# A change to a kernel

A Trainium2 kernel in raw Bass. Each change is traced through the code before it is run; then its result is given, and at the end why.

## The inputs

The reference program's inputs, by name, type and shape:

~~~text
x: float32 [64, 64, 256]
ctx_512: float32 [64, 64, 64]
L0_attn_Wq: float32 [16, 256, 16]
L0_attn_bq: float32 [16, 16]
L0_attn_Wk: float32 [4, 256, 16]
L0_attn_bk: float32 [4, 16]
L0_attn_Wv: float32 [4, 256, 16]
L0_attn_bv: float32 [4, 16]
L0_xattn_Wc: float32 [256, 256]
L0_xattn_bc: float32 [256]
L0_ffn_gate_weight: float32 [64, 256]
L0_ffn_Wg: float32 [64, 176, 256]
L0_ffn_Wu: float32 [64, 176, 256]
L0_ffn_Wd: float32 [64, 256, 176]
L0_ffn_Sg: float32 [352, 256]
L0_ffn_Su: float32 [352, 256]
L0_ffn_Sd: float32 [256, 352]
~~~

## The kernel

This version passes the check below. Parts that the changes do not touch are left out, as marked.

~~~python
import concourse.bass as bass
from concourse import mybir
from contextlib import ExitStack
F32 = mybir.dt.float32
BF16 = mybir.dt.bfloat16
I32 = mybir.dt.int32
U32 = mybir.dt.uint32
ALU = mybir.AluOpType
ACT = mybir.ActivationFunctionType
AX = mybir.AxisListType
B, S, E = 64, 64, 256
H, G, D = 16, 4, 16
NT = B * S // 128
GT = 4
NG = NT // GT
GB = 2 * GT
TOK = 128 * GT
HH = H // 2
HQ = H // 4
ZROW = (B * S + 96) * E // (128 * NG)
NZ = 262
FIRST, LAST = -12, 2 * NT + 10
# ... lines 23 to 32 left out
EB = 8
NOKEY = float(2 ** 20)
def due(value):
    return not isinstance(value, int) or value > 0
def ready(eng, value):
    return value if isinstance(value, int) else eng.to_reg(value)
def first(i):
    return isinstance(i, int) and i == 0
def before(i):
    return None if first(i) else i - 1
def unrolled(body, n):
    for i in range(n):
        body(i, i < n - 1)
def steps(eng, body, apart=1, n=NG):
    for i in range(apart):
        body(i, True)
    with eng.Fori(apart, n - 1) as i:
        body(i, True)
    body(n - 1, False)
class Ring:
    def __init__(self, uses):
        self.uses = uses
        self.at = {name: j for j, (name, _) in enumerate(uses)}
    def bank(self, name):
        return self.at[name] % NR
    def filled(self, name):
        return self.at[name] + 1
    def saved(self, name):
        j = self.at[name]
        who = self.uses[j][1]
        return who, sum(w == who for _, w in self.uses[:j + 1])
    def emptied(self, name):
# ... lines 65 to 72 stand in the diff
    return NG <= g < 2 * NG
def crossed(m):
    return NT <= m < 2 * NT
def routed(g):
    return NG <= g < 2 * NG
def ring_uses():
    uses = []
    for m in range(FIRST, LAST):
        if crossed(m - 2):
            uses.append((("OT", m - 2), "act"))
        if 0 <= m < 2 * NT:
            uses += [(("TP0", m), "act"), (("TP1", m), "act")]
        if crossed(m - 2):
            uses.append((("WC", m - 2), "dve"))
        if m % 4 == 1:
            if is_self((m + 7) // 4):
                uses.append((("XT0", (m + 7) // 4), "act"))
            if is_self((m + 3) // 4):
                uses.append((("Q1", (m + 3) // 4), "act"))
            if is_cross((m + 3) // 4):
                uses.append((("XT1", (m + 3) // 4), "act"))
            if routed((m - 9) // 4):
                uses.append((("LT", (m - 9) // 4), "dve"))
            if routed((m - 13) // 4):
                uses.append((("WP", (m - 13) // 4), "dve"))
        elif m % 4 == 2:
            if is_self((m + 6) // 4):
                uses.append((("XT1", (m + 6) // 4), "act"))
            if is_self((m + 2) // 4):
                uses.append((("VT", (m + 2) // 4), "act"))
        elif m % 4 == 3:
            if 0 <= (m + 5) // 4 < 2 * NG:
# ... lines 105 to 115 left out
def attention_phase(nc, ctx, mem, w):
    def sem(name):
        return ctx.enter_context(nc.semaphore(f"a_{name}"))
    X, ident, ident_bf, mask, half_pow, zeros = (mem[k] for k in ("X", "ident", "ident_bf", "mask", "half_pow", "zeros"))
    xh, xhT, qT, kT, kbd, vT, vbd, ET, E_, mx, mv, st, rstd, nmr, rc, att, oT = (
        mem[k] for k in ("xh", "xhT", "qT", "kT", "kbd", "vT", "vbd", "ET", "E", "mx", "amv", "ast", "arstd", "nmr",
                         "rc", "att", "oT"))
    Sc, O, banks = mem["Sc"], mem["O"], mem["ring"]
    xnT, WK, gate, desc, logT, lg, m4, r4, sc, gs, gs2, g8, gm, tmp, tmp2, t8, wa, rmv, rst, rrstd, rnmr = (
        mem[k] for k in ("xnT", "WK", "gate", "desc", "logT", "lg", "m4", "r4", "sc", "gs", "gs2", "g8", "gm", "tmp",
# ... lines 126 to 140 left out
    s_sc = sem("scores")
    s_mx = sem("score_max")
    s_sub = sem("score_shift")
    s_exp = sem("exp")
    s_pv = sem("pv")
# ... lines 146 to 156 left out
    s_rrs = sem("route_rstd")
    s_xn = sem("route_ln_out")
    s_row = [sem(f"rows_stored{k}") for k in range(2)]
    s_wst = [sem(f"weights_stored{k}") for k in range(2)]
    s_kept = sem("kept_scores")
    s_scaled = sem("scaled_scores")
    s_m4 = sem("logit_max")
    s_ex = sem("logit_exp")
    s_sm = sem("softmax_step")
    s_g8 = sem("groups_sorted")
    s_gm = sem("group_step")
    s_t8 = sem("experts_sorted")
    s_te = sem("experts_step")
    s_wa = sem("weights")
    s_wk = sem("weights_t_saved")
    saver = {"act": s_act, "dve": s_dve}
    ring = Ring(ring_uses())
    KDMA = 16 * H
    def bank(name):
        return banks[ring.bank(name)]
    def saved(name):
        who, count = ring.saved(name)
        return saver[who], count
    def emptied(name):
        who, count = ring.emptied(name)
        return saver[who], count
    with nc.Block() as block:
        @block.sync
        def _(sp):
            def block_keys(g):
                if is_self(g):
                    sp.wait_ge(s_k, g + 1)
# ... lines 189 to 195 stand in the diff
                        sp.dma_start(kbd[g % 2][D * h:D * (h + 1), c, :, h % HQ, :],
                                     kT[src:src + D, :].rearrange("p (b k) -> p b k", k=S)).then_inc(s_kbd, 16)
            def zero_rows(q):
                for y in w["sums"]:
                    sp.dma_start(y.rearrange("r e -> (r e)").rearrange("(q p a b) -> q p a b", q=NG, p=128, b=NZ)[q],
                                 zeros[:, 0:NZ].unsqueeze(1).to_broadcast([128, ZROW // NZ, NZ])).then_inc(s_zd, 16)
            def late_inputs():
                sp.dma_start(w["wc_sb"][:], w["wc"].rearrange("(c p) n -> p c n", p=128)).then_inc(s_ctx, 16)
                sp.dma_start(w["bc_sb"][:], w["bc"].partition_broadcast(128)).then_inc(s_ctx, 16)
                sp.dma_start(gate[:], w["gate"].rearrange("(c p) n -> p c n", p=128)).then_inc(s_ctx, 16)
            ctx_rows = w["ctx"].rearrange("(g n p) e -> g p n e", p=128, n=GT)
            ctx_keys = w["ctx"].rearrange("(g b k) e -> g k b e", k=S, b=GB)
            def load_ctx(i):
                if i >= 2:
                    sp.wait_ge(s_vb, 2 * (i - 1))
                sp.dma_start(w["ctxA"][:, i % 2], ctx_rows[i]).then_inc(s_c2[i % 2], 16)
                for h in range(2):
                    sp.dma_start(w["ctx2"][64 * h:64 * (h + 1), i % 2], ctx_keys[i]).then_inc(s_c2[i % 2], 16)
            rows = w["rows"][0:NT * 128, :].rearrange("(g t p) e -> g p t e", p=128, t=GT)
            def store_rows(g):
                sp.wait_ge(s_xn, GT * (g - NG + 1))
                sp.dma_start(rows[g - NG, :, :, 0:E], xhT[:, g % 2].rearrange("p c (a e) -> p (c a) e", e=E)).then_inc(s_row[g % 2], 16)
            def store_weights(g):
                sp.wait_ge(s_wa, g - NG + 1)
                sp.dma_start(rows[g - NG, :, :, E:E + NE], wa[:, g % 2, :, 0:NE]).then_inc(s_wst[g % 2], 16)
            x_rows = w["x"].rearrange("(n p) e -> p n e", p=128)
            for g in range(1, NG):
                sp.dma_start(X[:, g * GT:(g + 1) * GT, :], x_rows[:, g * GT:(g + 1) * GT, :]).then_inc(s_x, 16)
            for g in range(2 * NG):
                if g == 1:
                    sp.wait_ge(s_clr, 1)
                if routed(g - 3):
# ... lines 228 to 233 left out
                if g == 1:
                    late_inputs()
                    sp.dma_start(w["rows"][NT * 128:, :], zeros[0:CAP, 0:E + NE]).then_inc(s_zd, 16)
# ... lines 237 to 248 left out
        def _(pe):
# ... lines 250 to 253 left out
            def xt(g, v):
                out = empty_bank((f"XT{v}", g))
                for t in (0, 1):
                    pe.wait_ge(s_xh, 4 * g + 2 * v + t + 1)
                    for c in range(2):
                        last = nc.tensor.transpose(out[:, 256 * t + 128 * c:256 * t + 128 * (c + 1)],
                                                   xh[:, 2 * v + t, 128 * c:128 * (c + 1)], ident[:])
                last.then_inc(s_fill, 1)
            def project(name, weight, g):
                out = empty_bank(name)
                pe.wait_ge(*saved(("XT1", g)))
                for c in range(2):
                    last = nc.tensor.matmul(out[:], weight(c), xhT[:, g % 2, c, :], start=c == 0, stop=c == 1)
                last.then_inc(s_fill, 1)
            def keys(g):
                if is_self(g):
                    project(("K", g), lambda c: w["wkv_sb"][:, c, :], g)
                else:
                    out = empty_bank(("K", g))
                    if g == NG:
                        pe.wait_ge(s_ctx, 16 * 3)
                    pe.wait_ge(s_c2[g % 2], 48 * ((g - NG) // 2 + 1))
                    for u in range(2):
                        last = nc.tensor.transpose(out[:, 128 * u:128 * (u + 1)],
                                                   w["ctxA"][:, g % 2, 2 * u:2 * u + 2, :].rearrange("p t e -> p (t e)"),
                                                   ident[:])
                    last.then_inc(s_fill, 1)
            def queries(g, c):
                project((f"Q{c}", g), lambda e: w["wq_sb"][:, e, 128 * c:128 * (c + 1)], g)
            def values_t(g):
                out = empty_bank(("VT", g))
                pe.wait_ge(*saved(("K", g)))
                for b in range(GB):
# ... lines 287 to 313 stand in the diff
                for v in range(2):
                    out = empty_bank((f"TP{v}", m))
                    for j in range(4):
                        at = 512 * v + 128 * j
                        last = nc.tensor.transpose(out[:, 128 * j:128 * (j + 1)], E_[:, m % 2, at:at + 128], ident[:])
                    last.then_inc(s_fill, 1)
            def pv(m):
                g, t = m // GT, m % GT
                if t == 0:
                    if is_cross(g):
                        pe.wait_ge(s_vb, 2 * (g - NG + 1))
                    else:
                        pe.wait_ge(*saved(("VT", g)))
                pe.wait_ge(*saved(("TP1", m)))
                if m >= 1:
                    pe.wait_ge(s_att, m)
                for j in range(H // 2):
                    pair = pair_of(j)
                    for b in range(2):
                        last = nc.tensor.matmul(
                            O[64 * b:64 * (b + 1), 2 * VW * pair:2 * VW * (pair + 1)],
                            ET[:, m % 2, j, 64 * b:64 * (b + 1)],
                            vbd[:, g % 2, 2 * t + b, pair // 2].rearrange("p a v -> p (a v)"), start=True, stop=True)
                last.then_inc(s_pv, 1)
            def out_t(m):
                out = empty_bank(("OT", m))
                pe.wait_ge(s_att, m + 1)
                for c in range(2):
                    last = nc.tensor.transpose(out[:, 128 * c:128 * (c + 1)],
                                               att[:, m % 2, 128 * c:128 * (c + 1)], ident[:])
                last.then_inc(s_fill, 1)
            def wc(m):
                out = empty_bank(("WC", m))
                pe.wait_ge(*saved(("OT", m)))
                for c in range(2):
                    last = nc.tensor.matmul(out[:, 0:E], oT[:, m % 2, c, :], w["wc_sb"][:, c, :],
                                            start=c == 0, stop=c == 1)
                last.then_inc(s_fill, 1)
            def xn_t(g):
                for c in range(2):
                    out = empty_bank((f"XN{c}", g))
                    for t in range(GT):
                        if c == 0:
                            pe.wait_ge(s_xn, GT * (g - NG) + t + 1)
                        last = nc.tensor.transpose(out[:, 128 * t:128 * (t + 1)],
                                                   xhT[:, g % 2, t // 2, 256 * (t % 2) + 128 * c:256 * (t % 2) + 128 * (c + 1)],
                                                   ident[:])
                    last.then_inc(s_fill, 1)
            def logits(g):
                out = empty_bank(("LP", g))
                pe.wait_ge(*saved(("XN1", g)))
                for c in range(2):
                    last = nc.tensor.matmul(out[0:NE, :], gate[:, c, :], xnT[:, c, TOK * (g - NG):TOK * (g - NG + 1)],
                                            start=c == 0, stop=c == 1)
                last.then_inc(s_fill, 1)
            def logits_t(g):
                out = empty_bank(("LT", g))
                pe.wait_ge(*saved(("LP", g)))
                for t in range(GT):
                    last = nc.tensor.transpose(out[:, NE * t:NE * (t + 1)], logT[:, 128 * t:128 * (t + 1)],
                                               ident[0:NE, 0:NE])
                last.then_inc(s_fill, 1)
            def weights_t(g):
                out = empty_bank(("WP", g))
                pe.wait_ge(s_wa, g - NG + 1)
                for t in range(GT):
                    last = nc.tensor.transpose(out[:, 128 * t:128 * (t + 1)], wa[:, g % 2, t, :], ident[:])
# ... lines 381 to 388 stand in the diff
                    probs_t(m)
                if crossed(m - 2):
                    wc(m - 2)
                if m % 4 == 1:
                    if is_self((m + 7) // 4):
                        xt((m + 7) // 4, 0)
                    if is_self((m + 3) // 4):
                        queries((m + 3) // 4, 1)
                    if is_cross((m + 3) // 4):
                        xt((m + 3) // 4, 1)
                    if routed((m - 9) // 4):
                        logits_t((m - 9) // 4)
                    if routed((m - 13) // 4):
                        weights_t((m - 13) // 4)
                elif m % 4 == 2:
                    if is_self((m + 6) // 4):
                        xt((m + 6) // 4, 1)
                    if is_self((m + 2) // 4):
                        values_t((m + 2) // 4)
                elif m % 4 == 3:
                    if 0 <= (m + 5) // 4 < 2 * NG:
                        keys((m + 5) // 4)
                    if routed((m - 7) // 4):
                        xn_t((m - 7) // 4)
                else:
                    if is_self((m + 4) // 4):
                        queries((m + 4) // 4, 0)
                    if is_cross((m + 4) // 4):
# ... lines 417 to 424 stand in the diff
                act.wait_ge(s_rs, g + 1)
                if g >= 1:
                    act.wait_ge(s_fill, ring.filled((f"XT{t // 2}", g - 1)))
                nc.scalar.activation(xh[:, t, :], X[:, GT * (g % NG) + t, :], ACT.Identity,
                                     bias=nmr[:, g % 2, t:t + 1], scale=rstd[:, g % 2, t:t + 1]).then_inc(s_xh, 1)
            def xt(g, v):
                name = (f"XT{v}", g)
                act.wait_ge(s_fill, ring.filled(name))
                src = bank(name)[:].rearrange("p (t c q) -> p c t q", t=2, c=2)
                cols = slice(256 * v, 256 * (v + 1))
                if is_cross(g):
                    if v == 0:
                        act.wait_ge(s_sc, 4 * (g - 1))
                    nc.scalar.activation(qT[:, g % 2, :, cols].rearrange("p c (t q) -> p c t q", t=2), src,
                                         ACT.Identity, scale=SCALE).then_inc(s_act, 1)
                else:
                    nc.scalar.copy(xhT[:, g % 2, :, cols].rearrange("p c (t q) -> p c t q", t=2), src).then_inc(s_act, 1)
            def keys(g):
                name = ("K", g)
                act.wait_ge(s_fill, ring.filled(name))
                if g >= 1:
                    act.wait_ge(s_kbd, KDMA * g)
                src = bank(name)
                if is_cross(g):
                    for t in (0, 1):
                        last = nc.scalar.copy(kT[:].rearrange("p (u t q) -> p u t q", u=2, t=2)[:, :, t, :],
                                              src[64 * t:64 * (t + 1), 0:256].rearrange("p (u q) -> p u q", u=2))
                    last.then_inc(s_act, 1)
                else:
                    nc.scalar.activation(kT[:], src[0:64, :], ACT.Identity,
                                         bias=w["bkv_sb"][0:64, :]).then_inc(s_k, 1)
                    if g == 0:
                        first_keys()
                    src = src[64:128, :].rearrange("p (b k) -> p b k", k=S)
                    nc.scalar.activation(vT[64:128], src.unsqueeze(2).to_broadcast([64, GB, 2, S]),
                                         ACT.Identity, bias=w["bkv_sb"][64:128, :]).then_inc(s_act, 1)
            def queries(g, c):
                if c == 0 and g >= 2:
                    act.wait_ge(s_sc, 4 * (g - 1))
                name = (f"Q{c}", g)
                act.wait_ge(s_fill, ring.filled(name))
                nc.scalar.activation(qT[:, g % 2, c, :], bank(name)[:], ACT.Identity,
                                     scale=SCALE, bias=w["bqs_sb"][:, c:c + 1]).then_inc(s_act, 1)
            def values(g):
                name = ("VT", g)
                act.wait_ge(s_fill, ring.filled(name))
                if g == 0:
                    act.wait_ge(s_clr, 4)
                if g >= 2:
                    act.wait_ge(s_pv, 4 * (g - 1))
                for h in range(2):
                    rows = slice(64 * h, 64 * (h + 1))
                    last = nc.scalar.copy(vbd[rows, g % 2, :, :, h, 0:D],
                                          bank(name)[rows, :].rearrange("p (b g d) -> p b g d", g=G, d=D))
                last.then_inc(s_act, 1)
            def out_t(m):
                name = ("OT", m)
                act.wait_ge(s_fill, ring.filled(name))
                nc.scalar.copy(oT[:, m % 2].rearrange("p c q -> p (c q)"), bank(name)[:, 0:E]).then_inc(s_act, 1)
            def probs(m):
                if m >= 2:
                    act.wait_ge(s_pv, m - 1)
                for v in range(2):
                    name = (f"TP{v}", m)
                    act.wait_ge(s_fill, ring.filled(name))
                    nc.scalar.copy(ET[:, m % 2, 4 * v:4 * v + 4].rearrange("p j q -> p (j q)"),
                                   bank(name)[:]).then_inc(s_act, 1)
            def route_norm(g):
                act.wait_ge(s_rrs, g - NG + 1)
                if g >= NG + 2:
                    act.wait_ge(s_row[g % 2], 16 * ((g - NG) // 2))
                    act.wait_ge(s_fill, ring.filled(("XN1", g - 2)))
                else:
                    act.wait_ge(s_fill, ring.filled(("Q1", g - 2 if g - 2 < NG else NG - 1)))
                for t in range(GT):
                    nc.scalar.activation(xhT[:, g % 2, t // 2, 256 * (t % 2):256 * (t % 2 + 1)],
                                         X[:, GT * (g - NG) + t, :], ACT.Identity,
# ... lines 502 to 520 left out
            def exp(m):
                act.wait_ge(s_sub, m + 1)
                nc.scalar.activation(E_[:, m % 2, :], E_[:, m % 2, :], ACT.Exp).then_inc(s_exp, 1)
            def first_keys():
                act.wait_ge(s_k, 1)
                for h in range(HH):
                    src = 16 * (2 + h // HQ)
                    act.dma_start(kbd[0][D * h:D * (h + 1), 1, :, h % HQ, :],
                                  kT[src:src + D, :].rearrange("p (b k) -> p b k", k=S)).then_inc(s_kbd, 16)
# ... lines 530 to 532 left out
            for m in range(FIRST, LAST):
                if crossed(m - 2):
                    out_t(m - 2)
                if 0 <= m < 2 * NT:
# ... lines 537 to 562 left out
                if 0 <= m + 1 < 2 * NT:
                    exp(m + 1)
                if m % 4 == 1:
                    if is_self((m + 3) // 4):
                        queries((m + 3) // 4, 1)
                    if is_cross((m + 3) // 4):
                        xt((m + 3) // 4, 1)
                    if routed((m - 13) // 4):
                        weights_t((m - 13) // 4)
                elif m % 4 == 2:
                    if is_self((m + 2) // 4):
                        values((m + 2) // 4)
                elif m % 4 == 3:
                    if routed((m - 7) // 4):
                        xn_t((m - 7) // 4)
                else:
                    if is_self((m + 4) // 4):
                        queries((m + 4) // 4, 0)
                    if is_cross((m + 4) // 4):
                        xt((m + 4) // 4, 0)
                    if routed((m - 8) // 4):
                        logits((m - 8) // 4)
        @block.vector
        def _(dve):
            def stats(g, t):
                if g == 0 and t == 0:
                    dve.wait_ge(s_x0, 16)
                if g == 1 and t == 0:
                    dve.wait_ge(s_x, n_x)
                if is_cross(g) and t == 0:
                    dve.wait_ge(s_res, 4 * (g - NG) + 4)
                nc.vector.bn_stats(st[:, t, :], X[:, GT * (g % NG) + t, :]).then_inc(s_st, 1)
            def meanvar(g, t):
                if t == 0 and g >= 2:
                    dve.wait_ge(s_rs, g - 1)
# ... lines 598 to 611 stand in the diff
                o = O[:, 0:H * VW].rearrange("p (h v) -> p h v", v=VW)
                nc.vector.reciprocal(rc[:, m % 2, :], o[:, :, D]).then_inc(s_rc, 1)
            def output(m):
                o = O[:, 0:H * VW].rearrange("p (h v) -> p h v", v=VW)
                if crossed(m - 2):
                    dve.wait_ge(s_fill, ring.filled(("OT", m - 2)))
                elif m >= 2:
                    dve.wait_ge(s_res, m - 1)
                dve.wait_ge(s_rc, m + 1)
                nc.vector.tensor_tensor(att[:, m % 2, :].rearrange("p (h d) -> p h d", d=D), o[:, :, 0:D],
                                        rc[:, m % 2, :].unsqueeze(2).to_broadcast([128, H, D]),
                                        ALU.mult).then_inc(s_att, 1)
            def wc(m):
                name = ("WC", m)
                dve.wait_ge(s_fill, ring.filled(name))
                if m % GT == 0:
                    dve.wait_ge(s_b, m // GT - NG + 1)
                nc.vector.tensor_tensor(X[:, m - NT, :], bank(name)[:, 0:E], X[:, m - NT, :], ALU.add).then_inc(s_dve, 1)
            def route_stats(m):
                n = m - NT
                dve.wait_ge(s_dve, ring.saved(("WC", m))[1])
                nc.vector.bn_stats(rst[:, n % GT, :], X[:, n, :]).then_inc(s_rst, 1)
            def route_meanvar(m):
                n = m - NT
                if n % GT == 0 and n >= 2 * GT:
                    dve.wait_ge(s_rrs, n // GT - 1)
                dve.wait_ge(s_rst, n + 1)
                nc.vector.bn_aggr(rmv[:, n // GT % 2, n % GT, :], rst[:, n % GT, :]).then_inc(s_rmv, 1)
            def logits(g):
                i, name = g - NG, ("LT", g)
                dve.wait_ge(s_fill, ring.filled(name))
                lt = bank(name)[:, 0:GT * NE].rearrange("p (t e) -> p t e", e=NE)
                nc.vector.reduce_max(m4[:], lt, AX.X).then_inc(s_m4, 1)
                dve.wait_ge(s_m4, i + 1)
                nc.vector.tensor_tensor(lg[:], lt, m4[:].unsqueeze(2).to_broadcast([128, GT, NE]),
                                        ALU.subtract).then_inc(s_dve, 1)
            def groups(g):
# ... lines 649 to 652 left out
                nc.vector.reduce_sum(r4[:], lg[:], AX.X).then_inc(s_sm, 1)
                nc.vector.reduce_max(gs[:], lg[:].rearrange("p t (g e) -> p (t g) e", e=NE // NGRP),
                                     AX.X).then_inc(s_sm, 1)
# ... lines 656 to 691 left out
            for m in range(FIRST, LAST):
                if 0 <= m + 1 < 2 * NT:
# ... lines 694 to 703 left out
                if 0 <= m - 1 < 2 * NT:
# ... lines 705 to 707 left out
                if 0 <= m - 1 < 2 * NT:
# ... lines 709 to 724 left out
        def _(pool):
# ... lines 726 to 750 left out
            def keep(g):
                i = g - NG
                pool.wait_ge(s_gm, 5 * (i + 1))
                nc.gpsimd.tensor_tensor(tmp[:].rearrange("p t (g e) -> p (t g) e", e=NE // NGRP),
                                        lg[:].rearrange("p t (g e) -> p (t g) e", e=NE // NGRP),
                                        gm[:].unsqueeze(2).to_broadcast([128, GT * NGRP, NE // NGRP]),
                                        ALU.mult).then_inc(s_kept, 1)
                pool.wait_ge(s_kept, i + 1)
                nc.gpsimd.tensor_tensor(sc[:], tmp[:], r4[:].unsqueeze(2).to_broadcast([128, GT, NE]),
                                        ALU.mult).then_inc(s_scaled, 1)
            def weigh(g):
# ... lines 762 to 766 left out
                nc.gpsimd.tensor_tensor(wa[:, g % 2, :, 0:NE], sc[:], wa[:, g % 2, :, NE:2 * NE],
                                        ALU.mult).then_inc(s_wa, 1)
            def residual(m):
                pool.wait_ge(s_att, m + 1)
                nc.gpsimd.tensor_tensor(X[:, m, :], X[:, m, :], att[:, m % 2, :], ALU.add).then_inc(s_res, 1)
            def bias(g):
# ... lines 773 to 776 left out
                nc.gpsimd.tensor_tensor(X[:, GT * i:GT * (i + 1), :], X[:, GT * i:GT * (i + 1), :],
                                        w["bc_sb"][:].unsqueeze(1).to_broadcast([128, GT, E]),
# ... lines 779 to 787 left out
            nc.gpsimd.memset(kbd[1][:], 0.0).then_inc(s_clr, 1)
# ... lines 789 to 794 left out
            for m in range(FIRST, LAST):
# ... lines 796 to 809 left out
                if 0 <= m - 1 < NT:
                    residual(m - 1)
def shared_phase(nc, ctx, mem, w):
    def sem(name):
        return ctx.enter_context(nc.semaphore(f"h_{name}"))
    X, ident, xnT, WK, kw, top, tokf, slot, mark, lastk, sg, su, hT, sh, tokens = (
        mem[k] for k in ("X", "ident", "xnT", "WK", "kw", "top", "tokf", "slot", "mark", "lastk", "sg", "su", "hT",
# ... lines 817 to 833 left out
    with nc.Block() as block:
# ... lines 835 to 891 left out
        def _(pool):
# ... lines 893 to 900 left out
            def add(i):
                pool.wait_ge(s_sh, 2 * (i + 1))
                nc.gpsimd.tensor_tensor(X[:, bass.ds(GT * i, GT), :], X[:, bass.ds(GT * i, GT), :], sh[:],
# ... lines 904 to 907 left out
        def _(dve):
# ... lines 909 to 920 left out
            nc.vector.tensor_reduce(lastk[NE:128, 0:1], kw[NE:128, :], AX.X, ALU.min).then_inc(s_tok, 1)
            dve.wait_ge(s_tok, 3)
            nc.vector.tensor_scalar(lastk[NE:128, 1:2], lastk[NE:128, 0:1], float(NT * 128),
# ... lines 924 to 933 left out
            nc.vector.tensor_scalar(tokf[NE:128, 0:CAP - 1], mark[NE:128, 0:CAP - 1], float(NT * 128), None, ALU.add)
            nc.vector.tensor_scalar(tokf[NE:128, CAP - 1:CAP], lastk[NE:128, 2:3], -1.0, float(NT * 128),
# ... lines 936 to 941 left out
def experts_phase(nc, ctx, mem, w):
# ... lines 943 to 945 left out
        mem[k] for k in ("ident", "tokens", "xg", "xT", "sil", "hid", "outs", "wcol", "own", "lastone"))
# ... lines 947 to 962 left out
    with nc.Block() as block:
# ... lines 964 to 1092 left out
        def _(pool):
            def gather(i, j):
# ... lines 1095 to 1098 left out
                pool.indirect_dma_start(xg[:, j, :], None, w["rows"],
# ... lines 1100 to 1124 left out
def final_phase(nc, ctx, mem, w):
    def sem(name):
        return ctx.enter_context(nc.semaphore(f"f_{name}"))
    X, WK, lastsb, y0, y1 = (mem[k] for k in ("X", "WK", "lastsb", "y0", "y1"))
# ... lines 1129 to 1136 left out
    sums = [y[0:NT * 128, :].rearrange("(g t p) e -> g p t e", p=128, t=GT) for y in w["sums"]]
    out = w["out"].rearrange("(g t p) e -> g p t e", p=128, t=GT)
    with nc.Block() as block:
# ... lines 1140 to 1146 left out
        def _(act):
            for g in range(NG):
                act.wait_ge(s_x, g + 1)
                act.dma_start(out[g], X[:, GT * g:GT * (g + 1), :]).then_inc(s_out, 16)
            act.wait_ge(s_out, 16 * NG)
        @block.tensor
        def _(pe):
            pe.wait_ge(s_last, 16)
            for b in range(2 * NG):
                if b >= 8:
                    pe.wait_ge(s_xo, b - 7)
                for t in range(2):
                    at = 256 * b + 128 * t
                    last = nc.tensor.matmul(P[b % 8][:, E * t:E * (t + 1)], WK[0:NE, at:at + 128], lastsb[:],
# ... lines 1161 to 1163 left out
        def _(pool):
            for g in range(NG):
                rows = slice(GT * g, GT * (g + 1))
                pool.wait_ge(s_y[g], 32)
                nc.gpsimd.tensor_tensor(y0[:, rows, :], y0[:, rows, :], y1[:, rows, :], ALU.add).then_inc(s_sum, 1)
        @block.vector
        def _(dve):
            def over(b):
                dve.wait_ge(s_ov, b + 1)
                xt = X[:, 2 * b:2 * b + 2, :]
# ... lines 1174 to 1176 left out
            for g in range(NG):
# ... lines 1178 to 1182 left out
                rows = slice(GT * g, GT * (g + 1))
                nc.vector.tensor_tensor(X[:, rows, :], X[:, rows, :], y0[:, rows, :], ALU.add).then_inc(s_x, 1)
def decoder_layer(nc, x, ctx_rows, wq, bq, wk, bk, wv, bv, wc, bc, gate, sgu, sd, wgu, wd, out):
    ctx = ExitStack()
    with ctx:
        def sb(name, shape, dt=F32):
            return stack[-1].enter_context(nc.sbuf_tensor(name, shape, dt))
        def pb(name, shape, dt=F32):
            return stack[-1].enter_context(nc.psum_tensor(name, shape, dt))
        stack = [ctx]
        rows_d = nc.dram_tensor("rows_d", (NT * 128 + CAP, E + NE), F32, kind="Internal").ap()
        sums_d = [nc.dram_tensor(f"sum{k}_d", (NT * 128 + CAP, E), F32, kind="Internal").ap() for k in range(2)]
        lasts_d = nc.dram_tensor("lasts_d", (NE, E), F32, kind="Internal").ap()
        mem = {}
        mem["X"] = sb("X", [128, NT, E])
        mem["ident"] = sb("ident", [128, 128])
        mem["half_pow"] = sb("half_pow", [128, GT])
        mem["mv"] = sb("mv", [128, GT, 2])
        mem["st"] = sb("st", [128, GT, 6])
        mem["rstd"] = sb("rstd", [128, GT])
        w = dict(gate=gate, x=x, ctx=ctx_rows, wq=wq, bq=bq, wk=wk, bk=bk, wv=wv, bv=bv, wc=wc, bc=bc, rows=rows_d,
                 sums=sums_d, lasts=lasts_d, wgu=wgu, wd=wd, out=out)
        mem["WK"] = sb("WK", [128, NT * 128])
        early = ExitStack()
        stack.append(early)
        mem["xnT"] = sb("xnT", [128, 2, NT * 128])
        attn = ExitStack()
        stack.append(attn)
        for name, shape in (("gate", [128, 2, NE]), ("desc", [128, TOK]), ("logT", [NE, TOK]), ("lg", [128, GT, NE]),
                            ("m4", [128, GT]), ("r4", [128, GT]), ("sc", [128, GT, NE]), ("gs", [128, GT * NGRP]),
                            ("gs2", [128, GT * NGRP]), ("g8", [128, GT, 8]), ("gm", [128, GT * NGRP]),
                            ("tmp", [128, GT, NE]), ("tmp2", [128, GT, NE]), ("t8", [128, GT, 8]),
                            ("wa", [128, 2, GT, 2 * NE]), ("rmv", [128, 2, GT, 2]), ("rst", [128, GT, 6]),
                            ("rrstd", [128, 2, GT]), ("rnmr", [128, 2, GT])):
# ... lines 1217 to 1223 stand in the diff
        mem["arstd"] = sb("arstd", [128, 2, GT])
        mem["nmr"] = sb("nmr", [128, 2, GT])
        mem["xh"] = sb("xh", [128, GT, E])
        mem["xhT"] = sb("xhT", [128, 2, 2, TOK])
        mem["qT"] = sb("qT", [128, 2, 2, TOK])
        mem["kT"] = sb("kT", [64, TOK])
        mem["kbd"] = [sb(f"kbd{k}", [128, 2, GB, HQ, S]) for k in range(2)]
        mem["vT"] = sb("vT", [128, GB, 2, S])
        mem["vbd"] = sb("vbd", [128, 2, GB, G, 2, VW])
        mem["ET"] = sb("ET", [128, 2, H // 2, 128])
        mem["E"] = sb("E", [128, 2, H * S])
        mem["mx"] = sb("mx", [128, 2, H])
        mem["rc"] = sb("rc", [128, 2, H])
        mem["att"] = sb("att", [128, 2, E])
        mem["oT"] = sb("oT", [128, 2, 2, 128])
        w["wq_sb"] = sb("wq_sb", [128, 2, E])
        w["wkv_sb"] = sb("wkv_sb", [128, 2, 2 * G * D])
        w["wc_sb"] = sb("wc_sb", [128, 2, E])
        w["bq_sb"] = sb("bq_sb", [128, 2])
        w["bqs_sb"] = sb("bqs_sb", [128, 2])
        w["bkv_sb"] = sb("bkv_sb", [128, 1])
# ... lines 1245 to 1251 stand in the diff
        s_zero = ctx.enter_context(nc.semaphore("const_fill"))
        s_vconst = ctx.enter_context(nc.semaphore("constants_dve"))
        w["s_in"] = ctx.enter_context(nc.semaphore("inputs"))
        w["s_x0"] = ctx.enter_context(nc.semaphore("x_first"))
        w["s_x"] = ctx.enter_context(nc.semaphore("x_rest"))
        w["s_ctx"] = ctx.enter_context(nc.semaphore("ctx"))
        w["n_in"], w["n_x"] = 16 * 6, 16 * (NG - 1)
        s_half = ctx.enter_context(nc.semaphore("const_half"))
        with nc.Block() as block:
            @block.gpsimd
            def _(pool):
                for n, (m, value) in enumerate(((mem["ident"], 0.0), (mem["mask"], 0.0))):
                    nc.gpsimd.memset(m[:], value).then_inc(s_zero, 1)
                pool.wait_ge(s_zero, 2)
                nc.gpsimd.affine_select(out=mem["ident"][:], in_=mem["ident"][:], compare_op=ALU.not_equal, fill=1.0,
                                        base=0, pattern=[[-1, 128]], channel_multiplier=1).then_inc(s_const, 1)
                for h in range(2):
# ... lines 1269 to 1275 stand in the diff
                nc.gpsimd.iota(mem["desc"][:], pattern=[[-1, TOK]], base=NT * 128, channel_multiplier=0,
                               allow_small_or_imprecise_dtypes=True).then_inc(s_const, 1)
            @block.vector
            def _(dve):
                for h in range(2):
                    nc.vector.memset(mem["halfmask"][64 * h:64 * (h + 1), h:h + 1], 1.0)
                    nc.vector.memset(mem["halfmask"][64 * h:64 * (h + 1), 1 - h:2 - h], 0.0)
                nc.vector.memset(mem["kbd"][0][:], 0.0)
                nc.vector.memset(zeros[:], 0.0)
                dve.wait_ge(s_const, 1)
                nc.vector.tensor_copy(mem["ident_bf"][:], mem["ident"][:]).then_inc(s_vconst, 1)
            @block.sync
            def _(sp):
                x_rows = x.rearrange("(n p) e -> p n e", p=128)
                sp.dma_start(mem["X"][:, 0:GT, :], x_rows[:, 0:GT, :]).then_inc(w["s_x0"], 16)
                sp.dma_start(w["wkv_sb"][:, :, 0:G * D], wk.rearrange("(c p) n -> p c n", p=128)).then_inc(w["s_in"], 16)
                sp.dma_start(w["wkv_sb"][:, :, G * D:], wv.rearrange("(c p) n -> p c n", p=128)).then_inc(w["s_in"], 16)
                sp.dma_start(w["bkv_sb"][0:64, :], bk).then_inc(w["s_in"], 16)
                sp.dma_start(w["bkv_sb"][64:128, :], bv).then_inc(w["s_in"], 16)
                sp.dma_start(w["bq_sb"][:], bq).then_inc(w["s_in"], 16)
                sp.dma_start(w["wq_sb"][:], wq.rearrange("(c p) n -> p c n", p=128)).then_inc(w["s_in"], 16)
        attention_phase(nc, ctx, mem, w)
        attn.close()
        stack.pop()
        mem["banks"] = [pb(f"bank{k}", [128, 512]) for k in range(8)]
        mem["tokens"] = sb("tokens", [CAP, NE], I32)
        w["sgu_sb"] = sb("sgu_sb", [128, 2, 2 * MS])
        w["sd_sb"] = sb("sd_sb", [128, 3, E])
        w["wgu_sb"] = sb("wgu_sb", [128, EB, 8 * MH])
        w["wd_sb"] = sb("wd_sb", [MH, EB, 2 * E])
        w["s_w"] = [ctx.enter_context(nc.semaphore(f"expert_weights{j}")) for j in range(EB)]
        s_iota = ctx.enter_context(nc.semaphore("router_constants"))
# ... lines 1308 to 1320 left out
        mem["kw"] = sb("kw", [128, NT * 128])
# ... lines 1322 to 1330 left out
        with nc.Block() as block:
            @block.gpsimd
            def _(pool):
                nc.gpsimd.iota(mem["slot"][:], pattern=[[1, CAP]], base=0, channel_multiplier=0,
# ... lines 1335 to 1348 left out
        with nc.Block() as block:
            @block.gpsimd
            def _(pool):
# ... lines 1352 to 1354 left out
                for m, op, fill in ((mem["own"], ALU.not_equal, 0.0), (mem["lastone"], ALU.not_equal, 1.0)):
                    nc.gpsimd.affine_select(out=m[:], in_=m[:], compare_op=op, fill=fill, base=-(CAP - 1),
                                            pattern=[[0, 1]], channel_multiplier=1).then_inc(s_half, 1)
        experts_phase(nc, ctx, mem, w)
        mem["lastsb"] = sb("lastsb", [NE, E])
        mem["y0"] = sb("y0", [128, NT, E])
        mem["y1"] = sb("y1", [128, NT, E])
        final_phase(nc, ctx, mem, w)
def kernel(**inputs):
# ... lines 1364 to 1370 left out
    arrays = {
        "x": a["x"].reshape(B * S, E),
        "ctx_rows": a["ctx_512"].reshape(B * S, G * D),
# ... lines 1374 to 1392 left out
    aps["out"] = nc.dram_tensor("out_dram", (B * S, E), F32, kind="ExternalOutput").ap()
    decoder_layer(nc, **aps)
    r = run_bass_kernel_spmd(nc, [ins], core_ids=[0])
    return r.results[0]["out_dram"].reshape(B, S, E)
~~~

## The check

Each version is built for the chip and then run in the instruction-level simulator with its race detector on. The run must end, and the outputs must be finite and agree with the reference within bounds. A version can fail by a data race, a semaphore race, a deadlock, NaN or inf, wrong values, a read of memory that it has not written, or a refusal by the build. The simulator fills memory that was never written with NaN and refuses most reads of bytes that still belong to an earlier tile.

## Change 1, to the kernel above

~~~diff
--- before.py
+++ after.py
@@ -65,8 +65,8 @@
         j = self.at[name] - NR
         return self.saved(self.uses[j][0]) if j >= 0 else None
 def pair_of(j):
-    r, c, m = j // 4, j // 2 % 2, j % 2
-    return 4 * c + 2 * r + m
+    r, c = j // 2, j % 2
+    return 4 * c + r
 def is_self(g):
     return 0 <= g < NG
 def is_cross(g):
@@ -189,7 +189,7 @@
                 else:
                     sp.wait_ge(*saved(("K", g)))
                 if g >= 2:
-                    sp.wait_ge(s_sc, 4 * (g - 1))
+                    sp.wait_ge(s_sc, 2 * (g - 1))
                 for c in range(1 if g == 0 else 2):
                     for h in range(HH):
                         src = 16 * (2 * c + h // HQ)
@@ -287,27 +287,32 @@
                     last = nc.tensor.transpose(out[:, 64 * b:64 * (b + 1)],
                                                vT[64:128, b].rearrange("p a k -> p (a k)"), ident[64:128, 64:128])
                 last.then_inc(s_fill, 1)
-            def scores(m):
-                g, t = m // GT, m % GT
+            def scores(p):
+                g, t = 2 * p // GT, 2 * p % GT
                 cross = is_cross(g)
                 if t == 0:
                     pe.wait_ge(s_kbd, KDMA * (g + 1))
                     pe.wait_ge(*saved(("XT1" if cross else "Q1", g)))
-                if m >= 2:
-                    pe.wait_ge(s_sub, m - 1)
-                for c in range(2):
-                    if not cross:
-                        for r, b in ((0, 0), (1, 0), (0, 1), (1, 1)):
-                            rows = slice(64 * r, 64 * (r + 1))
-                            nc.tensor.matmul(Sc[m % 2][64 * b:64 * (b + 1), r, 256 * c:256 * (c + 1)],
-                                             ident_bf[rows, rows], mask[rows, :], start=True, stop=False)
-                    for r, b in ((0, 0), (1, 0), (0, 1), (1, 1)):
-                        rows = slice(64 * r, 64 * (r + 1))
-                        at = 128 * t + 64 * b
-                        last = nc.tensor.matmul(Sc[m % 2][64 * b:64 * (b + 1), r, 256 * c:256 * (c + 1)],
-                                                qT[rows, g % 2, c, at:at + 64],
-                                                kbd[g % 2][rows, c, 2 * t + b].rearrange("p h k -> p (h k)"),
-                                                start=cross, stop=True)
+                if p >= 1:
+                    pe.wait_ge(s_sub, 2 * p)
+                if not cross:
+                    for r in range(0, 4, 2):
+                        for k, b in ((0, 0), (1, 0), (0, 1), (1, 1)):
+                            rows = slice(64 * k, 64 * (k + 1))
+                            nc.tensor.matmul(Sc[64 * b:64 * (b + 1), r + k, :], ident_bf[rows, rows], mask[rows, :],
+                                             start=True, stop=False)
+                for n in range(2):
+                    for c in range(2):
+                        for b in range(2):
+                            at = 128 * (t + n) + 64 * b
+                            for r in range(4):
+                                rows = slice(32 * r, 32 * (r + 1))
+                                last = nc.tensor.matmul(
+                                    Sc[64 * b:64 * (b + 1), r, 256 * n + 128 * c:256 * n + 128 * (c + 1)],
+                                    qT[rows, g % 2, c, at:at + 64],
+                                    kbd[g % 2][rows, c, 2 * (t + n) + b, 2 * (r % 2):2 * (r % 2) + 2].rearrange(
+                                        "p h k -> p (h k)"), start=cross, stop=cross or (n == 1 and c == 1),
+                                    tile_position=(32 * r, 64 * b))
                 last.then_inc(s_sc, 1)
             def probs_t(m):
                 pe.wait_ge(s_exp, m + 1)
@@ -381,8 +386,8 @@
                 last.then_inc(s_fill, 1)
             pe.wait_ge(s_in, n_in)
             for m in range(FIRST, LAST):
-                if 0 <= m + 1 < 2 * NT:
-                    scores(m + 1)
+                if 0 <= m - 1 < 2 * NT:
+                    pv(m - 1)
                 if crossed(m - 2):
                     out_t(m - 2)
                 if 0 <= m < 2 * NT:
@@ -417,8 +422,8 @@
                         xt((m + 4) // 4, 0)
                     if routed((m - 8) // 4):
                         logits((m - 8) // 4)
-                if 0 <= m - 1 < 2 * NT:
-                    pv(m - 1)
+                if m % 2 == 0 and 0 <= m + 2 < 2 * NT:
+                    scores(m // 2 + 1)
         @block.scalar
         def _(act):
             def normalize(g, t):
@@ -598,14 +603,15 @@
                 dve.wait_ge(s_st, 4 * g + t + 1)
                 nc.vector.bn_aggr(mv[:, g % 2, t, :], st[:, t, :]).then_inc(s_mv, 1)
             def shift(m):
-                dve.wait_ge(s_sc, m + 1)
-                sc = Sc[m % 2][:].rearrange("p r (h k) -> p (r h) k", k=S)
-                nc.vector.reduce_max(mx[:, m % 2, :], sc, AX.X).then_inc(s_mx, 1)
+                dve.wait_ge(s_sc, m // 2 + 1)
+                sc = Sc[:, :, 256 * (m % 2):256 * (m % 2 + 1)].rearrange("p r (h k) -> p r h k", k=S)
+                nc.vector.reduce_max(mx[:, m % 2, :].rearrange("p (r h) -> p r h", r=4), sc, AX.X).then_inc(s_mx, 1)
                 if m >= 2:
                     dve.wait_ge(s_fill, ring.filled(("TP1", m - 2)))
                 dve.wait_ge(s_mx, m + 1)
-                nc.vector.tensor_tensor(E_[:, m % 2, :].rearrange("p (h k) -> p h k", k=S), sc,
-                                        mx[:, m % 2, :].unsqueeze(2).to_broadcast([128, H, S]),
+                nc.vector.tensor_tensor(E_[:, m % 2, :].rearrange("p (r h k) -> p r h k", r=4, k=S), sc,
+                                        mx[:, m % 2, :].rearrange("p (r h) -> p r h", r=4).unsqueeze(3).to_broadcast(
+                                            [128, 4, 4, S]),
                                         ALU.subtract).then_inc(s_sub, 1)
             def recip(m):
                 dve.wait_ge(s_pv, m + 1)
@@ -1217,7 +1223,7 @@
             mem[name] = sb(name, shape)
         mem["zeros"] = zeros = sb("zeros", [128, E + NE])
         mem["ident_bf"] = sb("ident_bf", [128, 128], BF16)
-        mem["mask"] = sb("mask", [128, HQ * S], BF16)
+        mem["mask"] = sb("mask", [128, HH * S], BF16)
         mem["halfmask"] = sb("halfmask", [128, 2])
         mem["amv"] = sb("amv", [128, 2, GT, 2])
         mem["ast"] = sb("ast", [128, GT, 6])
@@ -1245,7 +1251,7 @@
         w["bc_sb"] = sb("bc_sb", [128, E])
         w["ctxA"] = sb("ctxA", [128, 2, GT, G * D])
         w["ctx2"] = sb("ctx2", [128, 2, GB, G * D])
-        mem["Sc"] = [pb(f"Sc{k}", [128, 2, 512]) for k in range(2)]
+        mem["Sc"] = pb("Sc", [128, 4, 512])
         mem["O"] = pb("O", [128, 512])
         mem["ring"] = [pb(f"ring{k}", [128, 512]) for k in range(NR)]
         s_const = ctx.enter_context(nc.semaphore("constants"))
@@ -1269,7 +1275,7 @@
                     m = mem["mask"][64 * h:64 * (h + 1), :].rearrange("p (h k) -> p h k", k=S)
                     pool.wait_ge(s_const, h + 1)
                     nc.gpsimd.affine_select(out=m, in_=m, compare_op=ALU.is_ge, fill=MASKED,
-                                            base=0, pattern=[[0, HQ], [-1, S]],
+                                            base=0, pattern=[[0, HH], [-1, S]],
                                             channel_multiplier=1).then_inc(s_const, 1)
                 pool.wait_ge(s_const, 3)
                 nc.gpsimd.memset(mem["half_pow"][:], -0.5).then_inc(s_const, 1)
~~~

### Trace

1. Hunks in order.
 - `pair_of`: maps probability block j to a head pair.
 - SP `block_keys`: the wait on `s_sc` before `kbd` is refilled goes from 4(g-1) to 2(g-1).
 - PE `scores`: takes a pair index p, writes one `Sc` of four banks, uses 32-row tiles, waits on `s_sub`, and increments `s_sc` once per pair.
 - PE loop: `pv(m - 1)` moves to the top; `scores(m // 2 + 1)` goes to the bottom, on even m.
 - DVE `shift`: waits for `m // 2 + 1` on `s_sc` and reads half the columns of all four banks.
 - `mask`: 256 to 512 columns, with its fill pattern `[0, HH]`.
 - `Sc`: two tensors [128, 2, 512] become one [128, 4, 512].

2. Head order. `kbd` rows D*h hold head 8c+h at column h % 4. Row tile r (rows 32r to 32r+31) holds h = 2r and 2r+1, at columns 2(r % 2) and the next one. The new slice takes exactly those. The result lands in bank r at 256n + 128c, so a block of `E_` has order (r, c, a), and block j has r = j//2, c = j%2. The head pair is 4c + r, for instance j=3: r=1, c=1, pair 5, heads 10 and 11 = 8+2 and 8+3. `pair_of` agrees, and `pair // 2` in `vbd` with 2*VW columns follows it.

3. `Sc` size and reuse. Old: two tensors of 2 banks; new: one of 4. The total is unchanged. Does pair p overwrite scores still being read? PE waits `s_sub` at 2p, so shifts 0 to 2p-1 have finished, and the subtract is the last reader of `Sc`. DVE reads only after `s_sc` reaches m//2+1, after the final matmul of the pair; matmuls complete in program order. No engine pair meets in a bank there.

4. Accumulation. For self groups the mask matmul has `start=True` on all 512 columns of bank r+k, per 64-partition half b. Its bits are cleared per bank and written quadrants, so b=1 does not disturb b=0. The later matmuls have start False and add. For cross groups every matmul starts; each region is written once and nothing adds, so clearing the bits of a neighbouring region does no harm. `stop` has no hardware effect by the Trainium skill's PSUM page.

5. Row tiles and banks. Do two row tiles write one bank at once? Score tile r writes only bank r. Mask tiles use rows 64k and bank r+k, so bank 1 gets rows 64-127 first and rows 32-63 afterwards. Between those come the mask matmuls for banks 2 and 3, whose rows 0-63 tile for b=0 occupies the cells that score tile r=1, b=0 needs. Bank 2, rows 64-95, likewise follows the sixth mask matmul on its cells, and the fifth (same bank and half) was issued before the sixth with equal length. A small risk remains in the overlap of drains. Start partitions 0/32/64/96 and columns 0/64 are positions that the Trainium skill's tensor engine page allows.

6. DVE operands in `shift`: [128, 4, 4, 64] from PSUM, one PSUM input; the other, `mx`, is in SBUF and broadcast. `mx` order (r, h) matches. `mask` grows 512 bytes per partition and the pattern covers 8*64 = 512 columns, so every byte is filled.

7. Loop order on PE. p=0 is issued at m=-2, after Q1 of group 0 (m=-3). p=1 at m=0 waits `s_sub` 2. `pv(m - 1)` first in step m needs `TP1` of m-1, filled by PE in step m-1 and saved by ACT. That does not depend on anything later in PE's step.

8. All users of `s_sc`. With NT = 32 and NG = 8, pairs run 0 to 31, two per group, so the final value is 32. SP: 2(g-1) for group g means groups up to g-2 are scored, which is the needed condition for `kbd[g % 2]`. DVE is adapted. ACT has two more waits, in lines the diff does not alter:
 `if c == 0 and g >= 2: act.wait_ge(s_sc, 4 * (g - 1))` in `queries`, and
 `act.wait_ge(s_sc, 4 * (g - 1))` in `xt` for cross groups with v == 0.
 Do these values still arrive?

9. g=2: ACT waits for 4, so pairs 0 to 3. `queries(2, 0)` is ACT's step m=4. Pair 3 is PE's last action in step m=4, and it needs `s_sub` 6, so shift 5, whose input is pair 2, issued at m=2. Pair 3 starts at t=2, so it has no Q1 wait. ACT's `exp(5)` and the `TP` saves of step 4 precede the blocked call. Group 2 can pass, only later than before.

10. g=3: `queries(3, 0)` is ACT's step m=8 and waits for `s_sc` 8, so pairs 0 to 7. Pair 6 is the first of group 3 (2*6//4 = 3, t = 0) and executes `pe.wait_ge(*saved(("Q1", 3)))`. The save of Q1 for group 3 is ACT's `queries(3, 1)`, at m=9, after `queries(3, 0)` on the same in-order queue. So pair 6 needs ACT past the wait, while the wait needs pairs 6 and 7. The cycle is closed; the largest reachable value is 6 (pairs 0 to 5). Every schedule meets it, as no other printed line increments `s_sc`.

11. Had group 3 passed, the last cross group g=15 would ask for 56 against a final 32, also unreachable. Before m=8 the unchanged waits are stricter than needed, so they create no early race on `qT`.

12. Weighing. The head map, mask and bank reuse hold; the row-tile overlap of step 5 is only a possibility. The stale `4 * (g - 1)` waits on ACT stop the kernel with certainty in group 3. The forecast is a hang: ACT waits for `s_sc` 8, PE for Q1 of group 3, and the rest behind them.

Verdict before the run: it deadlocks (chance of passing: 3 in 100).

### Result

The version deadlocked.

~~~text
DeadlockException: Deadlock detected!
simulate(): machine quiescent with 7 timeline(s) still parked — deadlock:
  Core 0: PE waits for ACT, ACT waits for PE.
  The program has branches, so an instruction said to be still to come may never run.
  Core 0: PE is stuck at I-1134 (EventSemaphore, just before kernel.py:259): a_ring_act (Sem115) is 39 and must be >= 40. ACT I-4677 (Activation, kernel.py:471) would add 1, but comes 1 instruction after I-4676, where ACT is stuck; 216 more instructions would add to it.
  Core 0: ACT is stuck at I-4676 (EventSemaphore, just before kernel.py:471): a_scores (Sem121) is 6 and must be >= 8. PE I-1232 (Matmult, kernel.py:310) would add 1, but comes 88 instructions after I-1134, where PE is stuck; 25 more instructions would add to it.
  Core 0: DVE is stuck at I-5729 (Reciprocal, kernel.py:619): a_pv (Sem125) is 9 and must be >= 10. PE I-1161 (Matmult, kernel.py:338) would add 1, but comes 24 instructions after I-1134, where PE is stuck; 54 more instructions would add to it.
  Core 0: SP is stuck at I-184 (EventSemaphore, just before kernel.py:196): a_keys_saved (Sem117) is 4 and must be >= 5. ACT I-4715 (Activation, kernel.py:459) would add 1, but comes 24 instructions after I-4676, where ACT is stuck; 3 more instructions would add to it.
  Core 0: PL is stuck at I-7013 (TensorTensor, kernel.py:777): a_att (Sem127) is 9 and must be >= 10. DVE I-5732 (TensorTensor, kernel.py:627) would add 1, but comes 2 instructions after I-5729, where DVE is stuck; 54 more instructions would add to it.
~~~

## Trying a fix

Step 10 found this fault: ACT at line 471 holds `a_scores` 6 and needs 8, while PE at line 259 needs `a_ring_act` 40 from that ACT instruction. The unscaled `4 * (g - 1)` also stands in cross `xt`; both must count pairs, as SP does.

~~~diff
--- before.py
+++ after.py
@@ -440,5 +440,5 @@
                 if is_cross(g):
                     if v == 0:
-                        act.wait_ge(s_sc, 4 * (g - 1))
+                        act.wait_ge(s_sc, 2 * (g - 1))
                     nc.scalar.activation(qT[:, g % 2, :, cols].rearrange("p c (t q) -> p c t q", t=2), src,
                                          ACT.Identity, scale=SCALE).then_inc(s_act, 1)
@@ -466,5 +466,5 @@
             def queries(g, c):
                 if c == 0 and g >= 2:
-                    act.wait_ge(s_sc, 4 * (g - 1))
+                    act.wait_ge(s_sc, 2 * (g - 1))
                 name = (f"Q{c}", g)
                 act.wait_ge(s_fill, ring.filled(name))
~~~

Group g overwrites `qT[:, g % 2]`, last read by group g-2, whose final pair brings `s_sc` to 2(g-1). For g=3 that is 4, reached at PE's step m=2, before ACT's m=8; g=15 needs 28 of 32. The lower count still protects both halves of `qT`. The remaining risk is a fault first shown in later groups, such as the cross groups, or the row-tile bank sharing of step 5; a pass is likely. Chance of passing: 83 in 100.

The patched version passed the check.

The run confirms that the check passes with both waits counting pairs; it was not run on a chip. The patch cures the fault, adds no order beyond what `qT` needs and gives up no part of the change. Neither hunk ran alone, so the need for the `xt` one rests on arithmetic. The forecast's "reached at PE's step m=2" is false: count 4 needs pair 3, issued at m=4, still before m=8.

## Why change 1 failed

The rule that decides the case comes from the code: a wait must be met by increments that do not themselves stand behind it. Before the change, four increments per group made `4 * (g - 1)` mean "groups up to g-2 are scored", which protected the `qT` slot from being overwritten early. A chip would hang too: the Trainium skill's page on debugging hangs lists unsatisfiable semaphore waits as a cause.

The trace in hindsight. Steps 8 to 10 decided it. Step 12 is false in "PE for Q1 of group 3": PE had passed `pv(8)`, so it stopped in step m=9, where the printed loop calls `xt(4, 0)`, and did not reach pair 6 in step m=10. Step 10's Q1 wait would also block pair 6, but PE never gets there. The row-tile overlap of step 5 stands unchanged in the patched version; the simulator accepts it, which settles nothing about the chip. Line 259 stands in PE's `xt`, which step m=9 calls only as `xt(4, 0)`; the ring's size and `empty_bank` are left out, but the message names the save that it waits for, ACT's at line 471.

To carry over. When the unit that an increment counts changes, as here from a tile to a pair, recompute every wait on that semaphore on every engine, including those in unchanged lines, and compare the count asked with what the producer can issue before it depends on the waiter.
